# Row-vector transpose placement in the TensorE embedding prologue, and names of the expert-output load semaphores and of a diagonal-slice helper variable

A Trainium2 kernel in raw Bass, reviewed for correctness before it was run.

## The reference

~~~python
import numpy as np
import jax
import jax.numpy as jnp
def _softmax(x, axis=-1):
    return jax.nn.softmax(x, axis=axis)
def _gelu(x):
    return jax.nn.gelu(x, approximate=True)
def _silu(x):
    return jax.nn.silu(x)
def _sigmoid(x):
    return jax.nn.sigmoid(x)
def _layernorm(x, axis=-1, eps=1e-05):
    m = jnp.mean(x, axis=axis, keepdims=True)
    v = jnp.var(x, axis=axis, keepdims=True)
    return (x - m) / jnp.sqrt(v + eps)
def _scatter_add(tgt, idx, src, axis=0):
    return tgt.at[idx].add(src)
def _segment_sum(src, seg, n):
    return jax.ops.segment_sum(src, seg, n)
kernel_name = 'mk_vit_tower_d1_tok_img1024_r4_9976d6'
def setup_inputs(seed: int=0):
    np.random.seed(seed)
    _w = jnp.asarray
    def _rec_inputs():
        import jax
        import jax.numpy as jnp
        _rk = jax.random.key(seed)
        x = -0.000222058 + 0.999998 * jax.random.normal(jax.random.fold_in(_rk, 1), (64, 3, 64, 64), jnp.float32)
        return x
    x = _rec_inputs()
    def _L0_tok_setup():
        import jax, jax.numpy as jnp
        import numpy as np
        P = 16
        key = jax.random.key(seed)
        kx, kw, kb = jax.random.split(key, 3)
        B, C, H, W_ = (32, 3, 128, 128)
        in_dim, embed_dim = (C * P * P, 256)
        x = jax.random.normal(kx, (B, C, H, W_), dtype=jnp.float32)
        bound = 1.0 / np.sqrt(in_dim)
        W = jax.random.uniform(kw, (embed_dim, in_dim), minval=-bound, maxval=bound, dtype=jnp.float32)
        b = jax.random.uniform(kb, (embed_dim,), minval=-bound, maxval=bound, dtype=jnp.float32)
        return {'x': x, 'W': W, 'b': b}
    _L0_tok_all = _L0_tok_setup()
    _L0_tok_in = {k: v for k, v in _L0_tok_all.items() if k in ('W', 'b')}
    del _L0_tok_all
    def _L0_attn_setup():
        import jax, jax.numpy as jnp
        import numpy as np
        D = 256
        H = 4
        DK = 64
        DV = 128
        B, T = (4, 512)
        def _l2norm(t):
            return t * jax.lax.rsqrt(jnp.sum(t * t, axis=-1, keepdims=True) + 1e-06)
        key = jax.random.key(seed)
        ks = jax.random.split(key, 6)
        rn = lambda k, shape, scale: jax.random.normal(k, shape, jnp.float32) * scale
        return {'x': rn(ks[0], (B, T, D), 1.0), 'ln_w': jnp.ones((D,), jnp.float32), 'ln_b': jnp.zeros((D,), jnp.float32), 'Wq': rn(ks[1], (D, H * DK), D ** (-0.5)), 'Wk': rn(ks[2], (D, H * DK), D ** (-0.5)), 'Wv': rn(ks[3], (D, H * DV), D ** (-0.5)), 'Wb': rn(ks[4], (D, H), D ** (-0.5)), 'o_norm_w': jnp.ones((DV,), jnp.float32), 'Wo': rn(ks[5], (H * DV, D), (H * DV) ** (-0.5))}
    _L0_attn_all = _L0_attn_setup()
    _L0_attn_in = {k: v for k, v in _L0_attn_all.items() if k in ('ln_w', 'ln_b', 'Wq', 'Wk', 'Wv', 'Wb', 'o_norm_w', 'Wo')}
    del _L0_attn_all
    def _L0_ffn_setup():
        import jax, jax.numpy as jnp
        import numpy as np
        from math import sqrt
        B, S, D, H, E, K, FF = (2, 256, 256, 16, 8, 2, 1024)
        HD = D // H
        EPS = 1e-05
        def _rope_cache(seq_len, hd):
            inv_freq = 1.0 / 10000.0 ** (jnp.arange(0, hd, 2, dtype=jnp.float32) / hd)
            t = jnp.arange(seq_len, dtype=jnp.float32)
            freqs = t[:, None] * inv_freq[None, :]
            emb = jnp.concatenate([freqs, freqs], axis=-1)
            return (jnp.cos(emb), jnp.sin(emb))
        def _rotate_half(x):
            x1, x2 = jnp.split(x, 2, axis=-1)
            return jnp.concatenate([-x2, x1], axis=-1)
        def _layernorm(x, g, b):
            m = jnp.mean(x, axis=-1, keepdims=True)
            v = jnp.var(x, axis=-1, keepdims=True)
            return (x - m) * jax.lax.rsqrt(v + EPS) * g + b
        def _forward(x, Wq, bq, Wk, bk, Wv, bv, Wo, bo, Wg, bg, W1, b1, W2, b2, g1, be1, g2, be2):
            bsz, seq, d = x.shape
            q = (x @ Wq + bq).reshape(bsz, seq, H, HD).transpose(0, 2, 1, 3)
            k = (x @ Wk + bk).reshape(bsz, seq, H, HD).transpose(0, 2, 1, 3)
            v = (x @ Wv + bv).reshape(bsz, seq, H, HD).transpose(0, 2, 1, 3)
            cos, sin = _rope_cache(seq, HD)
            cos = cos[None, None]
            sin = sin[None, None]
            q = q * cos + _rotate_half(q) * sin
            k = k * cos + _rotate_half(k) * sin
            scores = jnp.einsum('bhqd,bhkd->bhqk', q, k) / sqrt(HD)
            attn = jax.nn.softmax(scores, axis=-1)
            ao = jnp.einsum('bhqk,bhkd->bhqd', attn, v)
            ao = ao.transpose(0, 2, 1, 3).reshape(bsz, seq, d)
            attn_out = ao @ Wo + bo
            x1 = _layernorm(x + attn_out, g1, be1)
            gate_logits = x1 @ Wg + bg
            gate_probs = jax.nn.softmax(gate_logits, axis=-1)
            topk_p, topk_i = jax.lax.top_k(gate_probs, K)
            topk_p = topk_p / jnp.sum(topk_p, axis=-1, keepdims=True)
            comb = jnp.sum(jax.nn.one_hot(topk_i, E, dtype=x.dtype) * topk_p[..., None], axis=-2)
            h = jax.nn.gelu(jnp.einsum('bsd,edf->bsef', x1, W1) + b1, approximate=False)
            y = jnp.einsum('bsef,efd->bsed', h, W2) + b2
            moe_out = jnp.einsum('bse,bsed->bsd', comb, y)
            return _layernorm(x1 + moe_out, g2, be2)
        key = jax.random.key(seed)
        ks = jax.random.split(key, 20)
        std = 0.02
        p = lambda k, sh: jax.random.normal(k, sh, dtype=jnp.float32) * std
        return {'x': jax.random.normal(ks[0], (B, S, D), dtype=jnp.float32), 'Wq': p(ks[1], (D, D)), 'bq': jnp.zeros((D,), jnp.float32), 'Wk': p(ks[2], (D, D)), 'bk': jnp.zeros((D,), jnp.float32), 'Wv': p(ks[3], (D, D)), 'bv': jnp.zeros((D,), jnp.float32), 'Wo': p(ks[4], (D, D)), 'bo': jnp.zeros((D,), jnp.float32), 'Wg': p(ks[5], (D, E)), 'bg': jnp.zeros((E,), jnp.float32), 'W1': p(ks[6], (E, D, FF)), 'b1': jnp.zeros((E, FF), jnp.float32), 'W2': p(ks[7], (E, FF, D)), 'b2': jnp.zeros((E, D), jnp.float32), 'g1': jnp.ones((D,), jnp.float32), 'be1': jnp.zeros((D,), jnp.float32), 'g2': jnp.ones((D,), jnp.float32), 'be2': jnp.zeros((D,), jnp.float32)}
    _L0_ffn_all = _L0_ffn_setup()
    _L0_ffn_in = {k: v for k, v in _L0_ffn_all.items() if k in ('Wq', 'bq', 'Wk', 'bk', 'Wv', 'bv', 'Wo', 'bo', 'Wg', 'bg', 'W1', 'b1', 'W2', 'b2', 'g1', 'be1', 'g2', 'be2')}
    del _L0_ffn_all
    return {'x': x, 'L0_tok_W': _L0_tok_in['W'], 'L0_tok_b': _L0_tok_in['b'], 'L0_attn_ln_w': _L0_attn_in['ln_w'], 'L0_attn_ln_b': _L0_attn_in['ln_b'], 'L0_attn_Wq': _L0_attn_in['Wq'], 'L0_attn_Wk': _L0_attn_in['Wk'], 'L0_attn_Wv': _L0_attn_in['Wv'], 'L0_attn_Wb': _L0_attn_in['Wb'], 'L0_attn_o_norm_w': _L0_attn_in['o_norm_w'], 'L0_attn_Wo': _L0_attn_in['Wo'], 'L0_ffn_Wq': _L0_ffn_in['Wq'], 'L0_ffn_bq': _L0_ffn_in['bq'], 'L0_ffn_Wk': _L0_ffn_in['Wk'], 'L0_ffn_bk': _L0_ffn_in['bk'], 'L0_ffn_Wv': _L0_ffn_in['Wv'], 'L0_ffn_bv': _L0_ffn_in['bv'], 'L0_ffn_Wo': _L0_ffn_in['Wo'], 'L0_ffn_bo': _L0_ffn_in['bo'], 'L0_ffn_Wg': _L0_ffn_in['Wg'], 'L0_ffn_bg': _L0_ffn_in['bg'], 'L0_ffn_W1': _L0_ffn_in['W1'], 'L0_ffn_b1': _L0_ffn_in['b1'], 'L0_ffn_W2': _L0_ffn_in['W2'], 'L0_ffn_b2': _L0_ffn_in['b2'], 'L0_ffn_g1': _L0_ffn_in['g1'], 'L0_ffn_be1': _L0_ffn_in['be1'], 'L0_ffn_g2': _L0_ffn_in['g2'], 'L0_ffn_be2': _L0_ffn_in['be2']}
def reference(x, L0_tok_W, L0_tok_b, L0_attn_ln_w, L0_attn_ln_b, L0_attn_Wq, L0_attn_Wk, L0_attn_Wv, L0_attn_Wb, L0_attn_o_norm_w, L0_attn_Wo, L0_ffn_Wq, L0_ffn_bq, L0_ffn_Wk, L0_ffn_bk, L0_ffn_Wv, L0_ffn_bv, L0_ffn_Wo, L0_ffn_bo, L0_ffn_Wg, L0_ffn_bg, L0_ffn_W1, L0_ffn_b1, L0_ffn_W2, L0_ffn_b2, L0_ffn_g1, L0_ffn_be1, L0_ffn_g2, L0_ffn_be2):
    import jax
    import jax.numpy as jnp
    def _L0_tok_ref(x, W, b):
        import jax, jax.numpy as jnp
        import numpy as np
        P = 16
        B, C, H, Wd = x.shape
        h, w = (H // P, Wd // P)
        patches = x.reshape(B, C, h, P, w, P).transpose(0, 2, 4, 1, 3, 5)
        patches = patches.reshape(B, h * w, C * P * P)
        return jnp.einsum('bld,ed->ble', patches, W) + b
    def _L0_attn_ref(x, ln_w, ln_b, Wq, Wk, Wv, Wb, o_norm_w, Wo):
        import jax, jax.numpy as jnp
        import numpy as np
        D = 256
        H = 4
        DK = 64
        DV = 128
        B, T = (4, 512)
        def _l2norm(t):
            return t * jax.lax.rsqrt(jnp.sum(t * t, axis=-1, keepdims=True) + 1e-06)
        Bx, Tx, _ = x.shape
        mu = jnp.mean(x, axis=-1, keepdims=True)
        var = jnp.mean((x - mu) ** 2, axis=-1, keepdims=True)
        normed = (x - mu) * jax.lax.rsqrt(var + 1e-05) * ln_w + ln_b
        silu = jax.nn.silu
        q = _l2norm(silu(normed @ Wq).reshape(Bx, Tx, H, DK)) * DK ** (-0.5)
        k = _l2norm(silu(normed @ Wk).reshape(Bx, Tx, H, DK))
        v = silu(normed @ Wv).reshape(Bx, Tx, H, DV)
        beta = jax.nn.sigmoid(normed @ Wb)
        qT = q.transpose(1, 0, 2, 3)
        kT = k.transpose(1, 0, 2, 3)
        vT = v.transpose(1, 0, 2, 3)
        bT = beta.transpose(1, 0, 2)
        def step(S, inp):
            qt, kt, vt, bt = inp
            pred = jnp.einsum('bhk,bhkv->bhv', kt, S)
            vd = bt[..., None] * (vt - pred)
            S = S + kt[..., None] * vd[..., None, :]
            o = jnp.einsum('bhk,bhkv->bhv', qt, S)
            return (S, o)
        S0 = jnp.zeros((Bx, H, DK, DV), x.dtype)
        _, oT = jax.lax.scan(step, S0, (qT, kT, vT, bT))
        o = oT.transpose(1, 0, 2, 3)
        o = o * jax.lax.rsqrt(jnp.mean(o * o, axis=-1, keepdims=True) + 1e-05) * o_norm_w
        out = o.reshape(Bx, Tx, H * DV) @ Wo
        return x + out
    def _L0_ffn_ref(x, Wq, bq, Wk, bk, Wv, bv, Wo, bo, Wg, bg, W1, b1, W2, b2, g1, be1, g2, be2):
        import jax, jax.numpy as jnp
        import numpy as np
        from math import sqrt
        B, S, D, H, E, K, FF = (2, 256, 256, 16, 8, 2, 1024)
        HD = D // H
        EPS = 1e-05
        def _rope_cache(seq_len, hd):
            inv_freq = 1.0 / 10000.0 ** (jnp.arange(0, hd, 2, dtype=jnp.float32) / hd)
            t = jnp.arange(seq_len, dtype=jnp.float32)
            freqs = t[:, None] * inv_freq[None, :]
            emb = jnp.concatenate([freqs, freqs], axis=-1)
            return (jnp.cos(emb), jnp.sin(emb))
        def _rotate_half(x):
            x1, x2 = jnp.split(x, 2, axis=-1)
            return jnp.concatenate([-x2, x1], axis=-1)
        def _layernorm(x, g, b):
            m = jnp.mean(x, axis=-1, keepdims=True)
            v = jnp.var(x, axis=-1, keepdims=True)
            return (x - m) * jax.lax.rsqrt(v + EPS) * g + b
        def _forward(x, Wq, bq, Wk, bk, Wv, bv, Wo, bo, Wg, bg, W1, b1, W2, b2, g1, be1, g2, be2):
            bsz, seq, d = x.shape
            q = (x @ Wq + bq).reshape(bsz, seq, H, HD).transpose(0, 2, 1, 3)
            k = (x @ Wk + bk).reshape(bsz, seq, H, HD).transpose(0, 2, 1, 3)
            v = (x @ Wv + bv).reshape(bsz, seq, H, HD).transpose(0, 2, 1, 3)
            cos, sin = _rope_cache(seq, HD)
            cos = cos[None, None]
            sin = sin[None, None]
            q = q * cos + _rotate_half(q) * sin
            k = k * cos + _rotate_half(k) * sin
            scores = jnp.einsum('bhqd,bhkd->bhqk', q, k) / sqrt(HD)
            attn = jax.nn.softmax(scores, axis=-1)
            ao = jnp.einsum('bhqk,bhkd->bhqd', attn, v)
            ao = ao.transpose(0, 2, 1, 3).reshape(bsz, seq, d)
            attn_out = ao @ Wo + bo
            x1 = _layernorm(x + attn_out, g1, be1)
            gate_logits = x1 @ Wg + bg
            gate_probs = jax.nn.softmax(gate_logits, axis=-1)
            topk_p, topk_i = jax.lax.top_k(gate_probs, K)
            topk_p = topk_p / jnp.sum(topk_p, axis=-1, keepdims=True)
            comb = jnp.sum(jax.nn.one_hot(topk_i, E, dtype=x.dtype) * topk_p[..., None], axis=-2)
            h = jax.nn.gelu(jnp.einsum('bsd,edf->bsef', x1, W1) + b1, approximate=False)
            y = jnp.einsum('bsef,efd->bsed', h, W2) + b2
            moe_out = jnp.einsum('bse,bsed->bsd', comb, y)
            return _layernorm(x1 + moe_out, g2, be2)
        return _forward(x, Wq, bq, Wk, bk, Wv, bv, Wo, bo, Wg, bg, W1, b1, W2, b2, g1, be1, g2, be2)
    h = _L0_tok_ref(x, L0_tok_W, L0_tok_b)
    h = h + _L0_attn_ref(_layernorm(h, axis=-1), L0_attn_ln_w, L0_attn_ln_b, L0_attn_Wq, L0_attn_Wk, L0_attn_Wv, L0_attn_Wb, L0_attn_o_norm_w, L0_attn_Wo)
    h = h + _L0_ffn_ref(_layernorm(h, axis=-1), L0_ffn_Wq, L0_ffn_bq, L0_ffn_Wk, L0_ffn_bk, L0_ffn_Wv, L0_ffn_bv, L0_ffn_Wo, L0_ffn_bo, L0_ffn_Wg, L0_ffn_bg, L0_ffn_W1, L0_ffn_b1, L0_ffn_W2, L0_ffn_b2, L0_ffn_g1, L0_ffn_be1, L0_ffn_g2, L0_ffn_be2)
    return h
_drawn_inputs = setup_inputs
def setup_inputs(seed=0):
    import zlib
    import numpy as np
    out = dict(_drawn_inputs(seed))
    spreads = {'L0_attn_ln_w': (1.0, 0.2),
     'L0_attn_ln_b': (0.0, 0.1),
     'L0_attn_o_norm_w': (1.0, 0.2),
     'L0_ffn_bq': (0.0, 0.8),
     'L0_ffn_bk': (0.0, 0.8),
     'L0_ffn_bv': (0.0, 0.692),
     'L0_ffn_bo': (0.0, 0.1),
     'L0_ffn_bg': (0.0, 0.444),
     'L0_ffn_b1': (0.0, 0.8),
     'L0_ffn_b2': (0.0, 0.32),
     'L0_ffn_g1': (1.0, 0.2),
     'L0_ffn_be1': (0.0, 0.1),
     'L0_ffn_g2': (1.0, 0.2),
     'L0_ffn_be2': (0.0, 0.1)}
    factors = {'L0_ffn_Wq': 8.0, 'L0_ffn_Wk': 8.0, 'L0_ffn_Wv': 3.354, 'L0_ffn_Wo': 2.747}
    for name, (base, spread) in spreads.items():
        noise = np.random.default_rng([zlib.crc32(name.encode()), seed]).standard_normal(out[name].shape)
        drawn = base * np.exp(spread * noise) if base else spread * noise
        out[name] = jnp.asarray(drawn.astype(out[name].dtype))
    for name, factor in factors.items():
        out[name] = (out[name] * factor).astype(out[name].dtype)
    return out
~~~

## The kernel before

This version passed the check below.

Parts that the change does not touch are left out, as marked.

~~~python
from contextlib import ExitStack
import numpy as np
import concourse.bass as bass
from concourse import mybir
F32 = mybir.dt.float32
F16 = mybir.dt.float16
I32 = mybir.dt.int32
ALU = mybir.AluOpType
ACT = mybir.ActivationFunctionType
AX = mybir.AxisListType.X
ds = bass.ds
P = 128
D = 256
DC = D // P
IMGS, SEQ = 64, 16
TOK = IMGS * SEQ
NT = TOK // P
KP = 768
KC = KP // P
H, DK, DV = 4, 64, 128
MH, MD = 16, 16
E, FF = 8, 1024
FC = FF // P
SLOT_TILES = 2 * TOK // P + E - 1
W = 64
EPS = 1e-5
RANKED = 12
CHOSEN, WEIGHED, MAPPED0, MAPPED1, ROUTED, WEIGHTS = 31, 36, 52, 53, 60, 68
C_ID = 0
C_NP = C_ID + P
C_MF = C_NP + 2 * W
C_COS = C_MF + P
C_SIN = C_COS + 8
C_KEYB = C_SIN + 16
C_HM = C_KEYB + 32
C_G = C_HM + 8
C_UP = C_G + P // W
C_ONE = C_UP + P
C_LT = C_ONE + P
C_TH = C_LT + 64
C_SL = C_TH + 8
C_SE = C_SL + SLOT_TILES
C_CHO = C_SE + SLOT_TILES
C_IO = C_CHO + 2 * NT
C_FREE = C_IO + P
C_END = C_FREE + SLOT_TILES
def constants():
# ... lines 48 to 73 left out
    c[:, C_IO:C_IO + P] = np.arange(P)
    return c
SEMS = """
x_in0 x_in1 const_in routing_const_in tokw_in rows_in bias_in attnw_in ffnw_in w1_in w2lo_in w2hi_in
exponents_set
wT_mm xT_even_ready wT_ready x_split0 x_split1 xT_mm xT_ready emb_mm h_ready hstat_raw hstat_mv hstat_ready r1_ready rt_ready
r2_ready n1_ready hres_ready rows_mm cols_ready
n2_ready n2_mm n2T_ready beta_mm qk_mm v_mm beta_act qk_act v_act beta_ready ssq
rn_ready qnorm_ready knorm_ready kb_ready y0_ready kqT_mm kT_mm kqT_ready kT_ready np_mm m_mm npc_ready m_ready
# ... lines 83 to 92 left out
def tower(nc, A, out):
    with ExitStack() as ctx:
        def sb(name, shape, dt=F32):
            return ctx.enter_context(nc.sbuf_tensor(name, shape, dt))
        S = {name: ctx.enter_context(nc.semaphore(name)) for name in SEMS}
        w1 = sb("w1", [P, E * DC * FF])
        w2 = sb("w2", [P, E * FC * D])
        XL = KC * 512
# ... lines 101 to 128 left out
        tokwT = work[:, 2 * KP:4 * KP]
        rows = work[0:76, 4 * KP:4 * KP + P]
        ident = con[:, C_ID:C_ID + P]
        def m(a, n):
            return misc[:, a:a + n]
        mv1, ve1, r1, rt, r2 = m(0, 16), m(16, 8), m(24, 8), m(32, 8), m(40, 8)
        mv3, ve3, r3 = m(48, 2), m(50, 1), m(51, 1)
# ... lines 136 to 144 left out
        ps = ctx.enter_context(nc.psum_tensor("ps", [P, 8, 512], F32))
        def bank(n, a=0, b=512):
            return ps[:, n, a:b]
        x1_dram = nc.dram_tensor("mixture_x", [TOK, D], F32, kind="Internal").ap()
        y_dram = nc.dram_tensor("choices_y", [2 * TOK + SLOT_TILES * P, D], F32, kind="Internal").ap()
        hi = w2[:, E * FC * D // 2:]
        kqT = hi[:, 0:512]
        y = [hi[:, 512:1024], hi[:, 1024:1536]]
        qk = hi[:, 1536:2048]
        xf = oT = hi[:, 2048:2560]
        nx = [hi[:, 2560:3072], nx1[:, :]]
        mf = m4f = hi[:, 3072:3584]
        m2f = m8f = junk = hi[:, 3584:4096]
        n2f = n8f = on = hi[:, 4096:4608]
        n4f = hi[:, 4608:5120]
        kexp = hi[:, 5120:7168]
        vbd = hi[:, 7168:8192]
        n2, n2T, h2 = (work[:, k * D:(k + 1) * D] for k in range(3))
        n3, n3b, n3T, vs, qT, aoT, xa, x1n = (work[:, (3 + k) * D:(4 + k) * D] for k in range(8))
        qkb, ta, sm, pT = (work[:, 11 * D + k * 512:11 * D + (k + 1) * 512] for k in range(4))
        tb, x1T = pT, work[:, 11 * D + 2048:12 * D + 2048]
        lg = sb("lg", [P, NT * E])
        prob, rank, sel0, sel1, chosen, comb = (nx1[:, 64 * k:64 * k + 64] for k in range(6))
        lmax, lsum = nx1[:, 384:384 + NT], nx1[:, 384 + NT:384 + 2 * NT]
        ahead, tied = sq, xgT_all
        o = 0
        small = []
        for _ in range(8):
            small.append(work[:, o:o + 72])
            o += 72
        combT = work[0:E, o:o + 2 * 512]
        o += 1024
        tile_ends = work[:, o:o + 2 * NT * SLOT_TILES]
        o += 2 * NT * SLOT_TILES
        choice_col = work[:, o:o + NT * SLOT_TILES].bitcast(F16)
        o += NT * SLOT_TILES
        onehot = [work[:, o + k * NT * P // 2:o + (k + 1) * NT * P // 2].bitcast(F16) for k in range(2)]
        cum, pick, place = small[0], small[1][:, 0:64], small[2][:, 0:64]
        total, tiles, begin, end = (small[3][:, 8 * k:8 * k + 8] for k in range(4))
        slots, slot_tile, in_tile = (small[4][:, 16 * k:16 * k + 16] for k in range(3))
        lead0, lead1, owner = small[5][:, 0:64], small[6][:, 0:64], small[7][:, 0:SLOT_TILES]
        choice, second = small[5][:, 0:SLOT_TILES], small[6][:, 0:SLOT_TILES]
        kb, kT = xgT
        weight_diag = [[wqk_f[:, :, :].rearrange("p c n -> p (c n)")],
                       [v[:, :, :].rearrange("p c n -> p (c n)") for v in (wv_f, wo_f)]]
        w1_stage = [[v.rearrange("p c n -> p (c n)") for v in (wqk_a[:, :, :], wv_a[:, :, :])],
                    [work[:, c * FF:(c + 1) * FF] for c in range(DC)]]
        gT = [work[:, (2 + u) * FF:(3 + u) * FF] for u in range(2)]
        ys = [work[:, 4 * FF + u * D:4 * FF + (u + 1) * D] for u in range(2)]
        tilee = sb("tilee", [P, SLOT_TILES], I32)
        slot_tok = sb("slot_tok", [P, SLOT_TILES], I32)
        slot_row = sb("slot_row", [P, SLOT_TILES], I32)
        wsel = m(304, 2 * NT)
        yg = w1[:, 0:2 * NT * D].rearrange("p (k t d) -> p k t d", k=2, t=NT)
        fin = w1[:, 2 * NT * D:3 * NT * D].rearrange("p (t d) -> p t d", t=NT)
        def diag_of(k, t):
            part, place_ = divmod(t, NT // len(weight_diag[k]))
            return weight_diag[k][part][:, place_ * P:(place_ + 1) * P]
        gathered = [ctx.enter_context(nc.semaphore(f"gathered{t}")) for t in range(NT)]
        def x_split(copy, half, c):
            src = x_raw[half][:, c * 1024:(c + 1) * 1024].rearrange("p (r w j) -> p r w j", r=16, w=4)
            dst = x_tok[half].rearrange("p (w c r j) -> p c r w j", w=4, c=3, r=16)[:, c]
            return copy(dst, src)
        def xT_in(half, q):
            return bank(4 + (KC * half + q) % 3).rearrange("p (w b) -> p w b", w=4)
        def xT_out(half, q):
            return xT[half][:, q * 512:(q + 1) * 512].rearrange("p (b w) -> p w b", w=4)
        def tile_of(buf, t):
            return buf[:, ds(t, 1), :].rearrange("p a d -> p (a d)")
        def eights(ap):
            return ap.rearrange("p (h f) -> p h f", f=8)
        def heads4(ap):
            return ap.rearrange("p (h d) -> p h d", h=H)
        def rep(ap, shape):
            return ap.broadcast_to(shape)
        def packed(ap):
            return ap.rearrange("p (h c) -> p h c", h=H)
        def is_first(t):
            return isinstance(t, int) and t == 0
        def is_last(t):
            return isinstance(t, int) and t == NT - 1
        def run_slots(eng, slot):
            slot(0, True, False, False)
            slot(1, True, True, False)
            with eng.Fori(2, NT - 1) as t:
                slot(t, True, True, True)
            slot(NT - 1, True, True, True)
            slot(NT, False, True, True)
            slot(NT + 1, False, False, True)
        block = ctx.enter_context(nc.Block())
        @block.sync
        def _(sp):
            def patches_in(half):
                for c in range(3):
                    src = A["x"][32 * half:32 * half + 32, c].rearrange("b (h r) w -> b h (r w)", r=16)
                    sp.dma_start(x_raw[half][:, c * 1024:(c + 1) * 1024], src).then_inc(S[f"x_in{half}"], 16)
            sp.dma_start(con[:, 0:C_UP], A["consts"][:, 0:C_UP]).then_inc(S["const_in"], 16)
            patches_in(0)
            sp.dma_start(tokw.rearrange("p (c k) -> p c k", c=DC),
                         A["L0_tok_W"].rearrange("(c p) k -> p c k", p=P)).then_inc(S["tokw_in"], 16)
            patches_in(1)
            r = 0
            for name, n in (("L0_attn_ln_w", 2), ("L0_attn_ln_b", 2), ("L0_attn_o_norm_w", 1), ("L0_ffn_bv", 2),
                            ("L0_ffn_g1", 2), ("L0_ffn_be1", 2)):
                sp.dma_start(rows[r:r + n, :], A[name].rearrange("(c p) -> c p", p=P)).then_inc(S["rows_in"], 16)
                r += n
            sp.dma_start(rows[r:r + E * FC, :],
                         A["L0_ffn_b1"].rearrange("e (c p) -> (e c) p", p=P)).then_inc(S["rows_in"], 16)
            for dst, name in ((tokb, "L0_tok_b"), (bqk[:, 0:D], "L0_ffn_bq"), (bqk[:, D:2 * D], "L0_ffn_bk"),
                              (bo, "L0_ffn_bo"), (g1, "L0_ffn_g1"), (be1, "L0_ffn_be1"), (g2, "L0_ffn_g2"),
                              (be2, "L0_ffn_be2"), (bg, "L0_ffn_bg")):
                sp.dma_start(dst, A[name].partition_broadcast(P)).then_inc(S["bias_in"], 16)
            for dst, name in ((wqk_a[:, :, 0:256], "L0_attn_Wq"), (wqk_a[:, :, 256:512], "L0_attn_Wk"),
                              (wv_a[:, :, :], "L0_attn_Wv"), (wb_a[:, :, :], "L0_attn_Wb"),
                              (wo_a[:, :, :], "L0_attn_Wo")):
                sp.dma_start(dst, A[name].rearrange("(c p) n -> p c n", p=P)).then_inc(S["attnw_in"], 16)
            for dst, name in ((wqk_f[:, :, 0:256], "L0_ffn_Wq"), (wqk_f[:, :, 256:512], "L0_ffn_Wk"),
                              (wv_f[:, :, :], "L0_ffn_Wv"), (wo_f[:, :, :], "L0_ffn_Wo"),
                              (wg_f[:, :, :], "L0_ffn_Wg")):
                sp.dma_start(dst, A[name].rearrange("(c p) n -> p c n", p=P)).then_inc(S["ffnw_in"], 16)
            sp.dma_start(b2_f[:, :], A["L0_ffn_b2"]).then_inc(S["ffnw_in"], 16)
            for e in range(E):
                sp.dma_start(w1[:, e * DC * FF:(e + 1) * DC * FF].rearrange("p (c f) -> p c f", c=DC),
                             A["L0_ffn_W1"][e].rearrange("(c p) f -> p c f", p=P)).then_inc(S["w1_in"], 16)
            sp.dma_start(con[:, C_UP:], A["consts"][:, C_UP:]).then_inc(S["routing_const_in"], 16)
            def w2_load(e, sem):
                sp.dma_start(w2[:, e * FC * D:(e + 1) * FC * D].rearrange("p (c d) -> p c d", c=FC),
                             A["L0_ffn_W2"][e].rearrange("(c p) d -> p c d", p=P)).then_inc(S[sem], 16)
            sp.wait_ge(S["emb_mm"], NT)
            for e in range(E // 2):
                w2_load(e, "w2lo_in")
            sp.wait_ge(S["vbd_zero"], 1)
            def slot(t, delta, attn, tail):
                if attn:
                    sp.wait_ge(S["vs_ready"], t)
                    for r in range(4):
                        for j in range(4):
                            sp.dma_start(
                                vbd[32 * r:32 * r + 32, j * D:(j + 1) * D].rearrange("p (g h d) -> p g h d", g=4, h=4)[:, :, r, :],
                                vs[32 * j:32 * j + 32, :].rearrange("p (g h d) -> p g h d", g=4, h=4)[:, :, r, :]
                            ).then_inc(S["vbd_in"], 16)
                if tail and not (isinstance(t, int) and t == NT + 1):
                    sp.wait_ge(S["x1_ready"], t - 1)
                    sp.dma_start(x1_dram[ds((t - 2) * P, P), :], tile_of(x1, t - 2)).then_inc(S["x1_out"], 16)
            run_slots(sp, slot)
            sp.wait_ge(S["awo_mm"], NT)
            for e in range(E // 2, E):
                w2_load(e, "w2hi_in")
            sp.wait_ge(S["y_out0"], 16 * (SLOT_TILES // 2 + 1))
            sp.wait_ge(S["y_out1"], 16 * (SLOT_TILES // 2))
            for t in range(NT):
                sp.dma_start(yg[:, :, t, :], y_dram[0:2 * TOK, :].rearrange("(k t p) d -> p k t d", k=2, t=NT)[:, :, t, :]
                             ).then_inc(gathered[t], 16)
            for t in range(NT):
                sp.wait_ge(S["fin_ready"], t + 1)
                sp.dma_start(out[t * P:(t + 1) * P, :], fin[:, t, :]).then_inc(S["out_done"], 16)
            sp.wait_ge(S["out_done"], 16 * NT)
        @block.gpsimd
        def _(pool):
            pool.memset(negh, -0.5).then_inc(S["exponents_set"], 1)
            pool.memset(spare_in, 0.0).then_inc(S["exponents_set"], 1)
            pool.memset(vbd, 0.0).then_inc(S["vbd_zero"], 1)
            pool.wait_ge(S["exponents_set"], 2)
            def inv_root(dst, src, n, sem):
                pool.tensor_tensor(dst, src, negh[:, 0:n], ALU.pow).then_inc(S[sem], 1)
            def hres_rows(half):
                for t in range(4 * half, 4 * half + 4):
                    pool.wait_ge(S["n1_ready"], t + 1)
                    pool.tensor_tensor(hres[:, t, :], hres[:, t, :], x1[:, t, :], ALU.add).then_inc(S["hres_ready"], 1)
            for half in range(2):
                a, b = 4 * half, 4 * half + 4
                pool.wait_ge(S["hstat_ready"], half + 1)
                inv_root(r1[:, a:b], ve1[:, a:b], 4, "r1_ready")
                var = mv1.rearrange("p (t k) -> p t k", k=2)[:, a:b, 1]
                pool.wait_ge(S["r1_ready"], half + 1)
                pool.tensor_tensor(rt[:, a:b], var, r1[:, a:b], ALU.mult).then_inc(S["rt_ready"], 1)
                pool.wait_ge(S["rt_ready"], 3 * half + 1)
                pool.tensor_tensor(rt[:, a:b], rt[:, a:b], r1[:, a:b], ALU.mult).then_inc(S["rt_ready"], 1)
                pool.wait_ge(S["rt_ready"], 3 * half + 2)
                pool.tensor_scalar(rt[:, a:b], rt[:, a:b], EPS, None, ALU.add).then_inc(S["rt_ready"], 1)
                pool.wait_ge(S["rt_ready"], 3 * half + 3)
                inv_root(r2[:, a:b], rt[:, a:b], 4, "r2_ready")
                pool.wait_ge(S["r2_ready"], half + 1)
                if half == 0:
                    pool.wait_ge(S["n1_ready"], 1)
                    pool.wait_ge(S["wT_mm"], 3)
                    pool.tensor_tensor(n2, x1[:, 0, :], rep(r2[:, 0:1], [P, D]), ALU.mult).then_inc(S["n2_ready"], 1)
                    hres_rows(0)
            def next_norm(t):
                pool.wait_ge(S["n2_mm"], t)
                pool.tensor_tensor(n2, tile_of(x1, t), rep(r2[:, ds(t, 1)], [P, D]), ALU.mult).then_inc(S["n2_ready"], 1)
            def qk_root(t):
                pool.wait_ge(S["ssq"], 3 * t + 3)
                inv_root(rn, ssq, 8, "rn_ready")
            def slot(t, delta, attn, tail):
                nxt = delta and not is_last(t)
                if nxt:
                    next_norm(t + 1)
                if attn:
                    pool.wait_ge(S["h2stat"], 3 * t)
                    inv_root(r3, ve3, 1, "r3_ready")
                    if tail:
                        pool.wait_ge(S["xa_ready"], t - 1)
                    pool.wait_ge(S["n3_ready"], t)
                    pool.tensor_tensor(n3b, n3, bo, ALU.add).then_inc(S["n3b_ready"], 1)
                if tail:
# ... lines 351 to 384 left out
            for t in range(SLOT_TILES):
                dispatch(t)
                if t == 4:
                    pool.wait_ge(S["route"], WEIGHTS)
                    for k in range(2):
                        n = NT // len(weight_diag[k])
                        for part, dst in enumerate(weight_diag[k]):
                            a = k * NT + part * n
                            pool.tensor_tensor(dst.rearrange("p (t j) -> p t j", t=n), rep(ident[:, None, :], [P, n, P]),
                                               rep(wsel[:, a:a + n][:, :, None], [P, n, P]), ALU.mult).then_inc(S["diag_ready"], 1)
                if t >= 4:
# ... lines 396 to 402 left out
        def _(act):
            for half in range(2):
                act.wait_ge(S[f"x_in{half}"], 48)
                x_split(act.copy, half, 1).then_inc(S[f"x_split{half}"], 1)
                for q in range(1, KC, 2):
                    act.wait_ge(S["xT_mm"], KC * half + q + 1)
                    act.copy(xT_out(half, q), xT_in(half, q)).then_inc(S["xT_ready"], 1)
            act.wait_ge(S["rows_mm"], 1)
            act.copy(cols[:, 0:75], bank(7, 0, 75)).then_inc(S["cols_ready"], 1)
            act.wait_ge(S["cols_ready"], 1)
# ... lines 413 to 499 left out
            turned_qk(0)
            run_slots(act, slot)
            act.wait_ge(S["x1_ready"], NT)
            act.dma_start(x1_dram[(NT - 1) * P:NT * P, :], x1[:, NT - 1, :]).then_inc(S["x1_out"], 16)
            act.wait_ge(S["route"], RANKED + 2)
            act.activation(lg[:, (NT - 1) * E:], lg[:, (NT - 1) * E:], ACT.Exp).then_inc(S["logit_exp"], 1)
            act.wait_ge(S["combT_mm"], 1)
            act.copy(combT, ps[0:E, 1:3, :].rearrange("p a b -> p (a b)")).then_inc(S["combT_ready"], 1)
            act.wait_ge(S["route"], ROUTED)
            def moe_act(t, u):
                e = act.value_load(tilee[0:1, ds(t, 1)], min_val=0, max_val=E - 1)
                act.wait_ge(S["hT_mm"], t + 1)
                for f in range(FC):
                    last = act.activation(gT[u][:, f * P:(f + 1) * P], bank(2 * u + f // 4, f % 4 * P, f % 4 * P + P),
                                          ACT.Gelu, bias=cols[:, ds(e * FC + (B1 + f), 1)])
                last.then_inc(S["act_ready"], 1)
            with act.Fori(0, SLOT_TILES // 2) as i:
                for u in range(2):
                    moe_act(2 * i + u, u)
            moe_act(SLOT_TILES - 1, 0)
        @block.tensor
        def _(pe):
            pe.wait_ge(S["const_in"], 16)
            for half in range(2):
                pe.wait_ge(S[f"x_split{half}"], 3)
                for q in range(KC):
                    n = KC * half + q
                    if n >= 3:
                        pe.wait_ge(S["xT_ready" if (n - 3) % 2 else "xT_even_ready"], (n - 3) // 2 + 1)
                    for w in range(4):
                        mm = pe.transpose(bank(4 + n % 3, w * P, w * P + P),
                                          x_tok[half][:, w * KP + q * P:w * KP + (q + 1) * P], ident)
                    mm.then_inc(S["xT_mm"], 1)
                if half == 0:
                    pe.wait_ge(S["tokw_in"], 16)
                    for q in range(KC):
                        for c in range(DC):
                            n = q * DC + c
                            mm = pe.transpose(bank(n // 4, n % 4 * P, n % 4 * P + P), tokw[:, c * KP + q * P:c * KP + (q + 1) * P],
                                              ident)
                        if n % 4 == 3:
                            mm.then_inc(S["wT_mm"], 1)
                pe.wait_ge(S["xT_ready"], 3 * half + 3)
                pe.wait_ge(S["xT_even_ready"], 3 * half + 3)
                pe.wait_ge(S["wT_ready"], 3)
                for tt in range(4):
                    t = 4 * half + tt
                    if t >= 4:
                        pe.wait_ge(S["h_ready"], t - 3)
                    for q in range(KC):
                        mm = pe.matmul(bank(t % 4, 0, D), xT[half][:, q * 512 + tt * P:q * 512 + (tt + 1) * P],
                                       tokwT[:, q * D:(q + 1) * D], start=(q == 0), stop=(q == KC - 1))
                    mm.then_inc(S["emb_mm"], 1)
            pe.wait_ge(S["rows_in"], 16 * 7)
            pe.transpose(bank(7, 0, 75), rows[0:75, :], ident[0:75, 0:75]).then_inc(S["rows_mm"], 1)
            pe.wait_ge(S["attnw_in"], 16 * 5)
            pe.wait_ge(S["ffnw_in"], 16 * 6)
            def turn_norm(t):
                pe.wait_ge(S["n2_ready"], t + 1)
                for c in range(DC):
                    mm = pe.transpose(bank(0, c * P, (c + 1) * P), n2[:, c * P:(c + 1) * P], ident)
                mm.then_inc(S["n2_mm"], 1)
            def project(dst, lhsT, w, sem):
                for c in range(DC):
                    mm = pe.matmul(dst, lhsT[:, c * P:(c + 1) * P], w[:, c, :], start=(c == 0), stop=(c == DC - 1))
                mm.then_inc(S[sem], 1)
            def project_qk(t):
                project(bank(1), n2T, wqk_a, "qk_mm")
            def project_beta(t):
                pe.wait_ge(S["n2T_ready"], t + 1)
                project(bank(0, 256, 260), n2T, wb_a, "beta_mm")
            def turn_qk(t):
                pe.wait_ge(S["knorm_ready"], t + 1)
                for p in range(2):
                    mm = pe.transpose(bank(3, p * P, (p + 1) * P), qk[:, 256 + p * P:256 + (p + 1) * P], ident)
                mm.then_inc(S["kT_mm"], 1)
                pe.wait_ge(S["kb_ready"], t + 1)
                for p in range(2):
                    pe.transpose(bank(1, p * 256, p * 256 + P), kb[:, p * P:(p + 1) * P], ident)
                    mm = pe.transpose(bank(1, p * 256 + P, p * 256 + 256), qk[:, p * P:(p + 1) * P], ident)
                mm.then_inc(S["kqT_mm"], 1)
            def turn_power(t, src, wait, sem):
                pe.wait_ge(S[wait], t + 1)
                for h in range(H):
                    mm = pe.transpose(bank(3, h * P, (h + 1) * P), src[:, h * P:(h + 1) * P], ident)
                mm.then_inc(S[sem], 1)
            def heads(dst, width, lhsT, rhs, step, sem):
                for h in range(H):
                    mm = pe.matmul(dst[:, h * width:(h + 1) * width], lhsT[:, h * P:(h + 1) * P],
                                   rhs[:, h * step:h * step + width], start=True, stop=True)
                mm.then_inc(S[sem], 1)
            def key_products(t):
                for hp in range(2):
                    for par in range(2):
                        r = slice(64 * par, 64 * par + 64)
                        kq = kqT[r, hp * 256:hp * 256 + 256].rearrange("p (a k) -> p a k", a=2)
                        for j in range(P // W):
                            mm = pe.matmul(ps[W * j:W * j + W, 1 + par, hp * 2 * W:hp * 2 * W + 2 * W],
                                           kT[r, hp * P + W * j:hp * P + W * j + W], kq[:, :, W * j:W * j + W],
                                           start=True, stop=True)
                mm.then_inc(S["np_mm"], 1)
                for hp in range(2):
                    for par in range(2):
                        r = slice(64 * par, 64 * par + 64)
                        for j in range(P // W):
                            mm = pe.matmul(ps[W * j:W * j + W, 3 * par, hp * W:hp * W + W],
                                           kqT[r, hp * 256 + W * j:hp * 256 + W * j + W],
                                           kT[r, hp * P + W * j:hp * P + W * j + W], start=True, stop=True)
                mm.then_inc(S["m_mm"], 1)
            def slot(t, delta, attn, tail):
                nxt = delta and not is_last(t)
                if attn:
# ... lines 612 to 614 left out
                    for h in range(H):
                        mm = pe.transpose(bank(1, h * P, (h + 1) * P), on[:, h * P:(h + 1) * P], ident)
                    mm.then_inc(S["oT_mm"], 1)
                if delta:
# ... lines 619 to 629 left out
                if tail:
                    pe.wait_ge(S["prob"], 3 * t - 3)
                    for c in range(4):
                        mm = pe.transpose(bank(7, c * P, (c + 1) * P), sm[:, c * P:(c + 1) * P], ident)
                    mm.then_inc(S["pT_mm"], 1)
                if delta:
# ... lines 636 to 649 left out
                if attn:
                    pe.wait_ge(S["n3_ready"], t)
                    for c in range(DC):
                        mm = pe.transpose(bank(4, c * P, (c + 1) * P), n3[:, c * P:(c + 1) * P], ident)
                    mm.then_inc(S["n3_mm"], 1)
                if tail:
# ... lines 656 to 672 left out
                if tail:
                    pe.wait_ge(S["x1n_ready"], t - 1)
                    for c in range(DC):
                        mm = pe.transpose(bank(7, 256 + c * P, 256 + (c + 1) * P), x1n[:, c * P:(c + 1) * P], ident)
                    mm.then_inc(S["x1T_mm"], 1)
                if delta:
                    pe.wait_ge(S["m8_ready"], t + 1)
                    heads(bank(2), W, m8f, nx[1][:, W:], 2 * W, "x4_mm")
                if attn:
                    pe.wait_ge(S["rope_ready"], t)
                    for c in range(4):
                        mm = pe.transpose(bank(5, c * P, (c + 1) * P), sm[:, c * P:(c + 1) * P], ident)
                    mm.then_inc(S["qkT_mm"], 1)
                if delta:
# ... lines 687 to 737 left out
            for t in range(NT):
                mm = pe.transpose(ps[0:E, 1 + t // 4, t % 4 * P:t % 4 * P + P], comb[:, t * E:(t + 1) * E], ident)
            mm.then_inc(S["combT_mm"], 1)
            pe.wait_ge(S["combT_ready"], 1)
# ... lines 742 to 756 left out
            pe.wait_ge(S["w2hi_in"], 16 * (E // 2))
            def turn_rows(t, u, wait_in, first):
                pe.wait_ge(S[f"slot_in{u}"], wait_in)
                if not first:
                    pe.wait_ge(S["xgT_ready"], t)
                for c in range(DC):
                    mm = pe.transpose(bank(7, c * P, (c + 1) * P), xg[u][:, c * P:(c + 1) * P], ident)
                mm.then_inc(S["xgT_mm"], 1)
            def up(t, u, first):
                pe.wait_ge(S["w1_staged"], t + 1)
                pe.wait_ge(S["xgT_ready"], t + 1)
                if not first:
                    pe.wait_ge(S["act_ready"], t - 1)
                for f in range(FC):
                    for c in range(DC):
                        mm = pe.matmul(bank(2 * u + f // 4, f % 4 * P, f % 4 * P + P),
                                       w1_stage[u][c][:, f * P:(f + 1) * P],
                                       xgT[u][:, c * P:(c + 1) * P], start=(c == 0), stop=(c == DC - 1))
                mm.then_inc(S["hT_mm"], 1)
            def down(t, u, e, first):
                pe.wait_ge(S["act_ready"], t + 1)
                if not first:
                    pe.wait_ge(S["ys_ready"], t)
                for f in range(FC):
                    mm = pe.matmul(bank(6, 0, D), gT[u][:, f * P:(f + 1) * P],
                                   w2[:, ds(e * (FC * D) + f * D, D)], start=(f == 0), stop=(f == FC - 1))
                mm.then_inc(S["down_mm"], 1)
            def expert(t):
                return pe.value_load(tilee[0:1, ds(t, 1)], min_val=0, max_val=E - 1)
            turn_rows(0, 0, 16, True)
            up(0, 0, True)
            turn_rows(1, 1, 16, False)
            up(1, 1, True)
            turn_rows(2, 0, 32, False)
            down(0, 0, expert(0), True)
            with pe.Fori(1, SLOT_TILES // 2) as i:
                up(2 * i, 0, False)
                turn_rows(2 * i + 1, 1, 16 * i + 16, False)
                down(2 * i - 1, 1, expert(2 * i - 1), False)
                up(2 * i + 1, 1, False)
                turn_rows(2 * i + 2, 0, 16 * i + 32, False)
                down(2 * i, 0, expert(2 * i), False)
            t = SLOT_TILES - 1
            up(t, 0, False)
            down(t - 1, 1, expert(t - 1), False)
            down(t, 0, expert(t), False)
            pe.wait_ge(S["x1b_ready"], NT)
            for t in range(NT):
                if t == 6:
                    pe.wait_ge(S["ys_ready"], SLOT_TILES)
                pe.matmul(bank(t, 0, D), ident, x1[:, t, :], start=True, stop=False)
            pe.wait_ge(S["diag_ready"], 3)
            for t in range(NT):
                pe.wait_ge(gathered[t], 16)
                for k in range(2):
                    mm = pe.matmul(bank(t, 0, D), diag_of(k, t), yg[:, k, t, :], start=False, stop=(k == 1))
                mm.then_inc(S["combined_mm"], 1)
        @block.vector
        def _(dve):
            def split(half):
                dve.wait_ge(S[f"x_in{half}"], 48)
                for c in (0, 2):
                    x_split(dve.tensor_copy, half, c).then_inc(S[f"x_split{half}"], 1)
            def turned_patches(half):
                if half == 1:
                    dve.wait_ge(S["x_split0"], 3)
                for q in range(0, KC, 2):
                    dve.wait_ge(S["xT_mm"], KC * half + q + 1)
                    dve.tensor_copy(xT_out(half, q), xT_in(half, q)).then_inc(S["xT_even_ready"], 1)
            def embed(half):
                for tt in range(4):
                    t = 4 * half + tt
                    dve.wait_ge(S["emb_mm"], t + 1)
                    dve.tensor_tensor(hres[:, t, :], bank(t % 4, 0, D), tokb, ALU.add).then_inc(S["h_ready"], 1)
                    dve.wait_ge(S["h_ready"], t + 1)
                    dve.bn_stats(bst[t], hres[:, t, :]).then_inc(S["hstat_raw"], 1)
                    dve.wait_ge(S["hstat_raw"], t + 1)
                    dve.bn_aggr(mv1[:, 2 * t:2 * t + 2], bst[t]).then_inc(S["hstat_mv"], 1)
                a, b = 4 * half, 4 * half + 4
                dve.wait_ge(S["hstat_mv"], b)
                dve.tensor_scalar(ve1[:, a:b], mv1.rearrange("p (t k) -> p t k", k=2)[:, a:b, 1], EPS, None,
                                  ALU.add).then_inc(S["hstat_ready"], 1)
            def first_norm(half):
                dve.wait_ge(S["r1_ready"], half + 1)
                for t in range(4 * half, 4 * half + 4):
                    dve.tensor_scalar(x1[:, t, :], hres[:, t, :], mv1[:, 2 * t:2 * t + 1], r1[:, t:t + 1],
                                      ALU.subtract, ALU.mult).then_inc(S["n1_ready"], 1)
            split(0)
            turned_patches(0)
            for n in range(3):
                dve.wait_ge(S["wT_mm"], n + 1)
                dve.tensor_copy(tokwT[:, n * 512:(n + 1) * 512], bank(n)).then_inc(S["wT_ready"], 1)
            split(1)
            dve.wait_ge(S["bias_in"], 16 * 9)
            embed(0)
            turned_patches(1)
            first_norm(0)
            embed(1)
            first_norm(1)
            def centred_rows(t):
                sm_ = sm.rearrange("p (h k) -> p h k", h=MH)
                dve.wait_ge(S["score_mm"], t)
                dve.tensor_tensor(sm_, bank(4).rearrange("p (h k) -> p h k", h=MH),
                                  rep(con[:, C_KEYB:C_KEYB + 32][:, None, :], [P, MH, 32]), ALU.add).then_inc(S["centre"], 1)
                dve.wait_ge(S["centre"], 3 * t - 2)
                dve.tensor_reduce(mx, sm_, AX, ALU.max).then_inc(S["centre"], 1)
                dve.wait_ge(S["centre"], 3 * t - 1)
# ... lines 864 to 872 left out
            def both(ap):
                ap = packed(ap)
                return ap[:, :, 0:W], ap[:, :, W:2 * W]
            def stationary(dst, src, sem):
                dve.tensor_tensor(dst.rearrange("p (h j c) -> p h j c", h=H, j=P // W), rep(src[:, :, None, :], [P, H, P // W, W]),
# ... lines 878 to 927 left out
            def te(ap):
                return ap.rearrange("p (t e) -> p t e", e=E)
            def choose(a, b):
                n = b - a
                def part(ap):
                    return ap[:, a * E:b * E]
                top, total_ = lmax[:, a:b], lsum[:, a:b]
                link(dve.tensor_reduce(top, te(part(lg)), AX, ALU.max))
                link(dve.tensor_tensor(te(part(lg)), te(part(lg)), rep(top[:, :, None], [P, n, E]), ALU.subtract))
                dve.wait_ge(S["logit_exp"], 1 if a == 0 else 2)
                link(dve.tensor_reduce(total_, te(part(lg)), AX, ALU.add))
                link(dve.reciprocal(total_, total_))
                link(dve.tensor_tensor(te(part(prob)), te(part(lg)), rep(total_[:, :, None], [P, n, E]), ALU.mult))
                four = [P, n, E, E]
                mine, other = rep(te(part(prob))[:, :, :, None], four), rep(te(part(prob))[:, :, None, :], four)
                more, same = ahead[:, 0:n * E * E], tied[:, 0:n * E * E]
                link(dve.tensor_tensor(more.rearrange("p (t e j) -> p t e j", e=E, j=E), other, mine, ALU.is_gt))
# ... lines 945 to 947 left out
                link(dve.tensor_tensor(more, more, same, ALU.add))
                link(dve.tensor_reduce(part(rank), more.rearrange("p (c j) -> p c j", j=E), AX, ALU.add))
                link(dve.tensor_scalar(part(sel0), part(rank), 0.5, None, ALU.is_lt))
                link(dve.tensor_scalar(part(chosen), part(rank), 1.5, None, ALU.is_lt))
                assert steps[0] % RANKED == 0
            def slot(t, delta, attn, tail):
# ... lines 954 to 1158 left out
            def step(ins):
                n[0] += 1
                ins.then_inc(S["tail"], 1)
                return n[0]
            for t in range(NT + 1):
                if t < NT:
# ... lines 1165 to 1180 left out
INPUTS = ["x", "L0_tok_W", "L0_tok_b", "L0_attn_ln_w", "L0_attn_ln_b", "L0_attn_Wq", "L0_attn_Wk", "L0_attn_Wv",
# ... lines 1182 to 1184 left out
def kernel(**inputs):
# ... lines 1186 to 1190 left out
    aps = {name[3:]: nc.dram_tensor(name, a.shape, F32, kind="ExternalInput").ap() for name, a in arrays.items()}
    out = nc.dram_tensor("out", (TOK, D), F32, kind="ExternalOutput").ap()
    tower(nc, aps, out)
    result = run_bass_kernel_spmd(nc, [arrays], core_ids=[0])
    return result.results[0]["out"].reshape(IMGS, SEQ, D)
~~~

## The change

TensorE now transposes the 75 staged parameter rows into per-partition columns right after the first half of the patch embedding. Until now it did so after both halves. The rows have long been loaded by then, so the transpose can use time in which TensorE would otherwise wait for the second half of the image. The per-tile semaphores of the final expert-output load become `choices_in`, and a local of `diag_of` becomes `column`, so that names say what they count.

~~~diff
--- before.py
+++ after.py
@@ -197,11 +197,11 @@
         wsel = m(304, 2 * NT)
         yg = w1[:, 0:2 * NT * D].rearrange("p (k t d) -> p k t d", k=2, t=NT)
         fin = w1[:, 2 * NT * D:3 * NT * D].rearrange("p (t d) -> p t d", t=NT)
         def diag_of(k, t):
-            part, place_ = divmod(t, NT // len(weight_diag[k]))
-            return weight_diag[k][part][:, place_ * P:(place_ + 1) * P]
-        gathered = [ctx.enter_context(nc.semaphore(f"gathered{t}")) for t in range(NT)]
+            part, column = divmod(t, NT // len(weight_diag[k]))
+            return weight_diag[k][part][:, column * P:(column + 1) * P]
+        choices_in = [ctx.enter_context(nc.semaphore(f"choices_in{t}")) for t in range(NT)]
         def x_split(copy, half, c):
             src = x_raw[half][:, c * 1024:(c + 1) * 1024].rearrange("p (r w j) -> p r w j", r=16, w=4)
             dst = x_tok[half].rearrange("p (w c r j) -> p c r w j", w=4, c=3, r=16)[:, c]
             return copy(dst, src)
@@ -293,9 +293,9 @@
             sp.wait_ge(S["y_out0"], 16 * (SLOT_TILES // 2 + 1))
             sp.wait_ge(S["y_out1"], 16 * (SLOT_TILES // 2))
             for t in range(NT):
                 sp.dma_start(yg[:, :, t, :], y_dram[0:2 * TOK, :].rearrange("(k t p) d -> p k t d", k=2, t=NT)[:, :, t, :]
-                             ).then_inc(gathered[t], 16)
+                             ).then_inc(choices_in[t], 16)
             for t in range(NT):
                 sp.wait_ge(S["fin_ready"], t + 1)
                 sp.dma_start(out[t * P:(t + 1) * P, :], fin[:, t, :]).then_inc(S["out_done"], 16)
             sp.wait_ge(S["out_done"], 16 * NT)
@@ -549,10 +549,11 @@
                     for q in range(KC):
                         mm = pe.matmul(bank(t % 4, 0, D), xT[half][:, q * 512 + tt * P:q * 512 + (tt + 1) * P],
                                        tokwT[:, q * D:(q + 1) * D], start=(q == 0), stop=(q == KC - 1))
                     mm.then_inc(S["emb_mm"], 1)
-            pe.wait_ge(S["rows_in"], 16 * 7)
-            pe.transpose(bank(7, 0, 75), rows[0:75, :], ident[0:75, 0:75]).then_inc(S["rows_mm"], 1)
+                if half == 0:
+                    pe.wait_ge(S["rows_in"], 16 * 7)
+                    pe.transpose(bank(7, 0, 75), rows[0:75, :], ident[0:75, 0:75]).then_inc(S["rows_mm"], 1)
             pe.wait_ge(S["attnw_in"], 16 * 5)
             pe.wait_ge(S["ffnw_in"], 16 * 6)
             def turn_norm(t):
                 pe.wait_ge(S["n2_ready"], t + 1)
@@ -806,9 +807,9 @@
                     pe.wait_ge(S["ys_ready"], SLOT_TILES)
                 pe.matmul(bank(t, 0, D), ident, x1[:, t, :], start=True, stop=False)
             pe.wait_ge(S["diag_ready"], 3)
             for t in range(NT):
-                pe.wait_ge(gathered[t], 16)
+                pe.wait_ge(choices_in[t], 16)
                 for k in range(2):
                     mm = pe.matmul(bank(t, 0, D), diag_of(k, t), yg[:, k, t, :], start=False, stop=(k == 1))
                 mm.then_inc(S["combined_mm"], 1)
         @block.vector
~~~

## The check

The check is the build for the chip, then a run in the instruction-level simulator with its race detector on. The run must end, and the outputs must be finite and agree with the reference within bounds. The ways it can end:

A. it passes
B. a data race: two accesses to the same memory (SBUF, PSUM or DRAM) that nothing orders, a PSUM bank conflict among them
C. a semaphore race: a wait that different increments can meet, or an increment or clear that is not ordered with a wait and can change what the wait sees
D. deadlock or hang: instructions wait on each other for ever, whether the build finds the cycle, the simulator stops, or the run times out
E. NaN or inf turns up in an output or on the way
F. wrong values: finite, but they differ from the reference by more than the check allows
G. a read of memory that was never written or still holds another tile's data, or an access out of bounds
H. the build refuses the kernel: no space, an operand or instruction that the hardware rules do not allow, or a check of the builder such as low-precision accumulation
I. the chip stops the program with an error

## The review, before the run

The renames come first. `choices_in` replaces `gathered` at its creation, in the sync loop's `.then_inc(choices_in[t], 16)` and in TensorE's `pe.wait_ge(choices_in[t], 16)`. There are still eight semaphores, each with one DMA and one full-count wait. `diag_of` does the same arithmetic with `column`. A leftover use of `gathered` in an omitted line would stop the build, but the only producer (sync) and the only consumer (TensorE) are both shown and changed. A clash with an omitted entry of `SEMS` is unlikely.

The real change is the transpose under `if half == 0`.

**Count.** The block runs once, so `rows_mm` still rises to exactly 1, which is what `act.wait_ge(S["rows_mm"], 1)` expects. `rows_in` gets six DMAs from the name loop and one for `L0_ffn_b1`, which is 7 × 16. The wait is for the full sum, so no partial completion can meet it. The row count is 2+2+1+2+2+2+64 = 75, all written before the read.

**Deadlock.** TensorE now blocks on `rows_in` before the second half's transposes. Sync issues those DMAs after `patches_in(1)` with no wait before them. Its first wait, `sp.wait_ge(S["emb_mm"], NT)`, comes much later. ScalarE waits on `rows_mm` only after its second-half copies, and these need second-half `xT_mm`, which TensorE raises after the row transpose. No cycle exists.

**PSUM.** Patch transposes use banks `4 + n % 3`, which are 4, 5 and 6. Weight transposes use `n // 4`, banks 0 to 2, and the embedding uses `t % 4`, banks 0 to 3. Bank 7 has no other user in this phase. The Trainium skill's PSUM page puts clearing of written bits and engine collisions at bank × quadrant, so the open groups in banks 0 to 3 and ScalarE's read of bank 7 do not touch each other. TensorE next writes bank 7 in the `tail` part of the slots. That comes after many ScalarE results that follow the `cols` copy in ScalarE's program, exactly as before.

**SBUF source.** `rows` is `work[0:76, 3072:3200]`. `tokwT` ends at 4·KP = 3072, so second-half matmuls do not overlap it. `qkb`, at 2816 to 3328, does reuse those bytes, but only in the attention slots. The read now happens earlier, so that reuse only gains distance.

**Lost implication.** This is the place that deserves the least trust. `rows_mm`, and through it `cols_ready`, used to imply that all eight embedding tiles were done. It now implies only four. Any engine using it as permission to overwrite `xT[1]`, `tokwT` or banks 0 to 3 would race.

- Sync takes its permission for the low half of `w2` from `emb_mm`.
- VectorE waits on `emb_mm` up to 8 in `embed(1)`.
- GpSimd's first `n2` overwrites `tokw` and is guarded by `wT_mm` 3.
- ScalarE's `cols` copy writes a separate column buffer. Its following `cols_ready` wait is for its own read-after-write.
- Later ScalarE work in the visible code evacuates TensorE results, apart from the store of `x1`, the in-place Exp on `lg` and the `value_load` of `tilee`, which wait for VectorE's `x1_ready` and `route`. The TensorE results follow the second-half matmuls in TensorE's program order, so their semaphores carry the missing ordering.
- `vbd` is zeroed at the start and never depended on `rows_mm`.

The omitted ScalarE lines after `cols_ready` are the only residue. A direct write there into the patch buffers or `tokwT`, or an access to banks 0 to 3, without a TensorE result could break it.

**Numerics and shapes.** Operands, the identity slice `ident[0:75, 0:75]`, the destination and the dtype are unchanged. `const_in` is awaited at the top of the TensorE block. No value changes.

Chances: A 93%, B 3%, C 1%, D 1%, E 0%, F 0.5%, G 0.5%, H 1%, I 0%.

Forecast: A

## The result

The version passed the check.

## Which parts matter

Each of these was run through the same check:

- the change without its part at lines 553 to 554 (from `pe.wait_ge(S["rows_in"], 16 * 7)`) of the kernel before: passed the check

## Why

The version passed. The run with lines 553 to 554 undone, which keeps the new names and leaves the row transpose after both halves, passed too. So both positions of the transpose are sound under this check. The renames built and ran in both runs, so no old use of `gathered` can be left in lines that the build executes, including the omitted ones.

**Increment count.** `if half == 0` lets the block run on one of the two trips, so `rows_mm` reaches 1. That meets `act.wait_ge(S["rows_mm"], 1)`. Without the guard, the second trip would write bank 7 again. ScalarE's `act.copy(cols[:, 0:75], bank(7, 0, 75))` could be reading it by then, and no line shown orders the two. That variant was not run.

**The wait that moved forward.** In TensorE's order, `pe.wait_ge(S["rows_in"], 16 * 7)` now stands before the second half's `pe.wait_ge(S[f"x_split{half}"], 3)`. The holder is sync. In its order the seven row loads come after `patches_in(1)` and before its first wait, `sp.wait_ge(S["emb_mm"], NT)`. Sync therefore issues them without needing TensorE.

Before the moved wait, TensorE needs the first-half patch copies and `wT_ready` at 3. VectorE makes its share in `split(0)`, `turned_patches(0)` and the `tokwT` loop, all ahead of its `bias_in` wait. ScalarE makes its share in its first trip. Nothing in that chain waits on `rows_mm`. If sync had waited for `emb_mm` at `NT` ahead of the row loads, TensorE would have stood at `rows_in` after four embedding tiles and sync at `emb_mm` for ever. Not run.

**Full sum of seven loads.** The loads share one semaphore, but TensorE waits for 112, which is every increment in the lines shown. A smaller count could be met by a mix of partly finished loads.

**PSUM.** Patch transposes use banks 4 to 6, from `4 + n % 3`. Weight transposes use banks 0 to 2, and embedding tiles use banks 0 to 3. Bank 7 is free in this phase. Had the destination been in banks 4 to 6, the second half's patch transposes would have overwritten it before ScalarE's copy, which comes after ScalarE's wait for `xT_mm` at 12. The first half's patch columns would not have been at risk, since TensorE has by then waited for `xT_ready` and `xT_even_ready` at 3.

**SBUF source.** `rows` begins at column 3072 of `work`, exactly where `tokwT` ends. The row counts 2+2+1+2+2+2+64 give the 75 partitions that are read.

**The lost edge.** `rows_mm` used to imply eight finished embedding tiles and now implies four. The visible reuses carry other waits. Sync loads the low half of `w2` after `emb_mm` at `NT`. VectorE reads each embedding bank after `emb_mm` at `t + 1`. GpSimd's first `n2` waits for `wT_mm` at 3. The omitted ScalarE lines cannot be read here, but the race detector reported no conflict.

**What is not settled.** No run gives a time, so neither a gain nor how early the rows arrive is known. No run breaks the guard, the count or the bank, so those consequences rest on the code alone.

## On a chip

The pass does not show how the engines overlap in time on a chip; the Trainium skill's PSUM page says that two engines on one bank and quadrant at once raise a collision error there. The code keeps the moved transpose in bank 7, away from the banks 0 to 6 in use around it, and ScalarE reads it only after `rows_mm`. Nothing shown is a chip run.

## The review in hindsight

The forecast was right. The deciding step was the list under "Lost implication": it saw that `rows_mm` "now implies only four" tiles and gave the wait behind each visible reuse. That is an ordering the move removes, and the detector found nothing that depended on it.

One check was thinner than its conclusion. "No cycle exists" was argued from sync and ScalarE, yet VectorE also stands in the chain: TensorE cannot reach the moved wait without VectorE's `xT_even_ready` and `wT_ready`. The code closes this, since VectorE does that work before `dve.wait_ge(S["bias_in"], 16 * 9)`, but the review did not say so. The doubt about a leftover `gathered` was fair and is answered by the two passing runs.

## What to carry to other kernels

When an instruction moves earlier on an in-order engine, check at least two things, besides that its source is written by then and its destination stays free from the new place until it is read. The waits that move with it must be fed by engines that do not need this engine's later work before they feed them. Its semaphore now vouches for less earlier work, so find every reader that relied on the old meaning. When the move lands inside a loop, recount the increments over all trips against each wait.
